# A change to a kernel

A Trainium2 kernel in Tile. Each change is traced through the code before it is run; then its result is given, and at the end why.

## The inputs

From the reference program:

~~~python
kernel_name = 'mk_decoder_postln_d1_seqx_r4_93de76'
~~~

The reference program's inputs, by name, type and shape:

~~~text
x: float32 [8, 256, 512]
ctx_2048: float32 [8, 256, 512]
L0_attn_Wq: float32 [512, 512]
L0_attn_Wk: float32 [512, 512]
L0_attn_Wv: float32 [512, 512]
L0_attn_Wo: float32 [512, 512]
L0_attn_Wdown: float32 [32, 32]
L0_attn_Wup: float32 [32, 32]
L0_xattn_decay: float32 [1, 16, 1]
L0_ffn_gate_cp: float32 [8134]
L0_ffn_up_cp: float32 [8134]
L0_ffn_down_cp: float32 [8134]
~~~

## The kernel

This version passes the check below.

~~~python
from contextlib import ExitStack
import numpy as np
import concourse.bass as bass
import concourse.tile as tile
from concourse import mybir
from concourse.masks import make_identity
from concourse._compat import with_exitstack
F32 = mybir.dt.float32
U32 = mybir.dt.uint32
AF = mybir.ActivationFunctionType
ALU = mybir.AluOpType
AX = mybir.AxisListType
PSUM = bass.MemoryType.PSUM
P = 128
B, T, D = 8, 256, 512
NH, DH = 16, 32
NT = B * T
DC = D // P
INTER = 2048
NCTRL = INTER * D * 10 // 1289
EPS = 1e-5
GT = 512
NG = NT // GT
TC = GT // P
ND = 4
NTILE = INTER // P
NSUM = 8
NSEG = 4
ROT = 244
WIN = 11
STEP, SPAN = 8, 129
RAW = 4 * WIN
K2 = 64
CH = 64
BASE = (
    (0, 0, 0, 0),
    (1, 1, 2, 1),
    (3, 3, 4, 4),
    (5, 5, 6, 6),
    (7, 7, 8, 8),
    (9, 9, 10, 9),
    (12, 11, 12, 11),
    (13, 13, 13, 13),
)
ALONE = (1070, 1135, 1477, 2003, 2025, 2047)
F32_MAX = float(np.finfo(np.float32).max)
def ffn_plan():
    n = INTER * D
    t = np.linspace(0.0, NCTRL - 1.0, n, dtype=np.float64)
    step = (NCTRL - 1.0) / (n - 1.0)
    period = (n - 1.0) / (NCTRL - 1.0)
    piece = np.clip(np.floor(t).astype(np.int64), 0, NCTRL - 2)
    first = (-(float(INTER) * np.arange(D))) % period
    first[first == 0] = period
    order = np.roll(np.argsort(first, kind="stable"), -ROT)
    outs, bounds = [], []
    exact = np.full(INTER, -1)
    for d in range(ND):
        rows = order[d * P : (d + 1) * P]
        lead = first[rows[0]]
        at = first[rows] + np.where(first[rows] < lead - 1e-9, period, 0.0)
        wins = []
        for j in range(-1, 18):
            b = np.clip(np.ceil(at + period * j - 1e-9).astype(int), 0, INTER)
            if b.max() > 0 and b.min() < INTER:
                wins.append((b.min(), b.max()))
                exact[b.min() : b.max()] = d
        outs.append(rows)
        bounds.append(wins)
    copies, perm = [], []
    for d in range(ND):
        todo = sorted(int(h) for h in outs[d])
        runs = []
        for r in range(26):
            m = [h for h in todo if h % 26 == r]
            while m:
                c = 1
                while c < len(m) and m[c] == m[0] + 26 * c:
                    c += 1
                runs.append((m[0], c))
                m = m[c:]
        runs.sort(key=lambda x: (x[1], x[0] // 26, x[0]))
        while runs:
            h0, c = runs.pop(0)
            best = []
            for nxt in [x for x in runs if x[1] == c]:
                dr, chain = nxt[0] - h0, [nxt]
                while (h0 + dr * (len(chain) + 1), c) in runs:
                    chain.append((h0 + dr * (len(chain) + 1), c))
                if len(chain) > len(best):
                    best = chain
            for x in best:
                runs.remove(x)
            dr = best[0][0] - h0 if best else 0
            copies.append((len(perm), h0, len(best) + 1, dr, c))
            for a in range(len(best) + 1):
                perm += [h0 + dr * a + 26 * m for m in range(c)]
        outs[d] = np.array(perm[d * P :])
    kg = piece.reshape(INTER, D)
    knots = [np.flatnonzero(np.diff(kg[i])) + 1 for i in range(INTER)]
    lows = [min(max(STEP * t - 1, 0), SPAN - WIN) for t in range(NTILE)]
    lows = [[a + SPAN * s for s in range(4)] for a in lows]
    may = [[t for t in range(NTILE) if all(any(a <= b <= a + WIN for a in lows[t]) for b in k)] for k in knots]
    segs = []
    for wins in bounds:
        edges = [0] + [x for w in wins for x in w] + [INTER]
        segs.append([(edges[2 * s], edges[2 * s + 1]) for s in range(len(wins) + 1)])
    seg_of = [
        np.array([next(s for s, (a, b) in enumerate(segs[d] + [(0, INTER)]) if a <= i < b) for i in range(INTER)])
        for d in range(ND)
    ]
    def covers(u, d):
        return range(BASE[u][d], BASE[u][d] + NSEG - (u == 0))
    def sums_for(i, d):
        if i in ALONE:
            return [0]
        return [u for u in range(NSUM) if all(e == d or seg_of[e][i] in covers(u, e) for e in range(ND))]
    room = P // ND // NSUM
    held = {(t, d, u): [] for t in range(NTILE) for d in range(ND) for u in range(NSUM)}
    choices = [
        [(t, d, u) for t in may[i] for d in ((exact[i],) if exact[i] >= 0 else range(ND)) for u in sums_for(i, d)]
        for i in range(INTER)
    ]
    def place(i, seen):
        for k in choices[i]:
            if k in seen:
                continue
            seen.add(k)
            if len(held[k]) < room:
                held[k].append(i)
                return True
            for other in list(held[k]):
                if any(k2 not in seen for k2 in choices[other]):
                    held[k].remove(other)
                    if place(other, seen):
                        held[k].append(i)
                        return True
                    held[k].append(other)
        return False
    for i in sorted(range(INTER), key=lambda i: len(choices[i])):
        assert place(i, set())
    def nodes(a, b):
        x = np.arange(a, b, dtype=np.float64)
        if b - a <= 4:
            at = np.concatenate([x, np.full(4 - len(x), float(a))])
            return at, np.eye(max(len(x), 1), 4)[: len(x)]
        at = (a + b - 1) / 2.0 - (b - 1 - a) / 2.0 * np.cos(np.pi * (np.arange(4) + 0.5) / 4)
        f = np.ones((len(x), 4))
        for k in range(4):
            for m in range(4):
                if m != k:
                    f[:, k] *= (x - at[m]) / (at[k] - at[m])
        return at, f
    def taps(sample, k):
        f = sample * step - k
        b = np.stack(
            [
                -0.5 * f + f**2 - 0.5 * f**3,
                1.0 - 2.5 * f**2 + 1.5 * f**3,
                0.5 * f + 2.0 * f**2 - 1.5 * f**3,
                -0.5 * f**2 + 0.5 * f**3,
            ]
        )
        return b, np.stack([np.clip(k + a, 0, NCTRL - 1) for a in (-1, 0, 1, 2)])
    parts = [
        np.array([sorted(held[t, d, u])[m] for d in range(ND) for m in range(room) for u in range(NSUM)])
        for t in range(NTILE)
    ]
    up_b = np.zeros((4, P, INTER // 2))
    up_i = np.zeros((4, P, INTER // 2), np.int64)
    mom = np.zeros((P, DC, 2, 64))
    for t in range(NTILE):
        places = [(np.arange(WIN)[:, None] + np.array(lows[t], dtype=np.float64)).reshape(-1)]
        inside = []
        edges = [0] + [x for a in lows[t] for x in (a, min(a + WIN, D))] + [D]
        for s in range(5):
            a, b = edges[2 * s], edges[2 * s + 1]
            inside.append(min(a, D - 1))
            at = np.full(4, float(inside[-1]))
            if b > a:
                at, f = nodes(a, b)
                for c in (s - 1, s):
                    lo, hi = max(a, c * P), min(b, (c + 1) * P)
                    if 0 <= c < DC and lo < hi:
                        mom[lo - c * P : hi - c * P, c, s - c, t :: NTILE] = f[lo - a : hi - a]
                assert a >= (s - 1) * P and b <= (s + 1) * P
            places.append(at)
        places = np.concatenate(places)
        rows = parts[t][None, :]
        within = np.concatenate([np.minimum(places[:RAW], D - 1).astype(int), np.repeat(inside, 4)])[:, None]
        b, i = taps(rows * D + places[:, None], piece[rows * D + within])
        b = b * (places < D)[None, :, None]
        at = slice(t % 2 * K2, (t % 2 + 1) * K2), slice(t // 2 * P, (t // 2 + 1) * P)
        up_b[:, at[0], at[1]], up_i[:, at[0], at[1]] = b, i
    fact = [[nodes(a, b) if b > a else (np.full(4, float(min(a, INTER - 1))), None) for a, b in s] for s in segs]
    dn_b = np.zeros((4, P, (NTILE + ND) * P))
    dn_i = np.zeros((4, P, (NTILE + ND) * P), np.int64)
    sums = np.zeros((P, NTILE, K2))
    alone = {}
    for t in range(NTILE):
        rows = parts[t]
        for d in range(ND):
            q = slice(d * 32, (d + 1) * 32)
            sample = outs[d][None, :] * INTER + rows[q, None]
            dn_b[:, q, t * P : (t + 1) * P], dn_i[:, q, t * P : (t + 1) * P] = taps(sample, piece[sample])
        for p, i in enumerate(rows):
            u = p % NSUM
            r = t % NSUM + NSUM * (p // NSUM)
            for d in range(ND):
                if d == p // 32:
                    continue
                s = seg_of[d][i]
                if i in ALONE:
                    free = [s for s in range(NSEG) if s not in covers(0, d) or segs[d][s][0] == segs[d][s][1]]
                    taken = alone.setdefault(d, [])
                    taken.append(i)
                    x = free[(len(taken) - 1) // 4] * 4 + (len(taken) - 1) % 4
                    sums[r, t // NSUM * NSUM + u, x * ND + d] = 1.0
                else:
                    x = (s - BASE[u][d]) * 4 + np.arange(4)
                    sums[r, t // NSUM * NSUM + u, x * ND + d] = fact[d][s][1][i - segs[d][s][0]]
    for u in range(NSUM):
        for d in range(ND):
            col = slice((NTILE + d) * P, (NTILE + d + 1) * P)
            for s in range(NSEG):
                a, b = segs[d][BASE[u][d] + s]
                at, inner = fact[d][BASE[u][d] + s][0], np.full(4, min(a, INTER - 1))
                if u == 0 and (s not in covers(0, d) or a == b):
                    at, inner = np.zeros(4), np.zeros(4, np.int64)
                    for k in range(min(4, len(alone[d]))):
                        at[k] = inner[k] = alone[d].pop(0)
                r = ((u % 2 * 16 + s * 4 + np.arange(4)) * 4 + u // 2)[:, None]
                c = np.arange(col.start, col.stop)[None, :]
                inner = piece[outs[d][None, :] * INTER + inner[:, None]]
                dn_b[:, r, c], dn_i[:, r, c] = taps(outs[d][None, :] * INTER + at[:, None], inner)
    assert not any(alone.values())
    return lows, mom, up_b, up_i, dn_b, dn_i, sums, copies, perm
def chunked(*parts):
    return np.ascontiguousarray(np.stack([a.reshape(4, P, -1, CH).transpose(2, 1, 0, 3) for a in parts], 2))
def blocks(a):
    o = np.zeros((P, P), np.float32)
    for j in range(0, P, DH):
        o[j : j + DH, j : j + DH] = a
    return o
class Ordered:
    class Engine:
        def __init__(self, tc, engine):
            self.tc, self.engine = tc, engine
        def __getattr__(self, name):
            f = getattr(self.engine, name)
            return lambda *a, **k: self.tc.keep_in_program_order(f(*a, **k))
    def __init__(self, tc):
        for name in ("tensor", "vector", "scalar", "gpsimd", "sync"):
            setattr(self, name, self.Engine(tc, getattr(tc.nc, name)))
@with_exitstack
def decoder_kernel(ctx: ExitStack, tc: tile.TileContext, x, xT, ctxT, wq, wkT, wvT, woT, wdownT, wup, decay, up_taps, down_taps, mom_f, sum_f, out, plan):
    nc = tc.nc
    scale = 1.0 / float(np.sqrt(DH))
    lows, copies = plan
    const = ctx.enter_context(tc.tile_pool(name="const", bufs=1, side="left"))
    small = ctx.enter_context(tc.tile_pool(name="small", bufs=4, side="left"))
    rows = ctx.enter_context(tc.tile_pool(name="rows", bufs=6, side="left"))
    ps_big = ctx.enter_context(tc.tile_pool(name="ps_big", bufs=4, space=PSUM))
    ps_mm = ctx.enter_context(tc.tile_pool(name="ps_mm", bufs=4, space=PSUM))
    ident = const.tile([P, P], F32, name="ident")
    make_identity(nc, ident)
    neghalf = const.tile([P, 4], F32, name="neghalf")
    nc.gpsimd.memset(neghalf, -0.5)
    x2 = const.tile([P, NT // P, D], F32, name="x2")
    wg = const.tile([P, INTER // 2], F32, name="wg")
    wu = const.tile([P, INTER // 2], F32, name="wu")
    wd = const.tile([P, (NTILE + ND) * P], F32, name="wd")
    done = ExitStack()
    last = done.enter_context(tc.tile_pool(name="last", bufs=1, side="right"))
    mid = ExitStack()
    att = mid.enter_context(tc.tile_pool(name="att", bufs=1, side="right"))
    first = ExitStack()
    early = first.enter_context(tc.tile_pool(name="early", bufs=1, side="right"))
    nc = Ordered(tc)
    units, chains = [], []
    def slot():
        for c in list(chains):
            if next(c, c) is c:
                chains.remove(c)
    def fill(n):
        for i in range(n):
            if units:
                next(units[0][1])
                units[0][2] -= 1
                if not units[0][2]:
                    units.pop(0)
            if i % 2:
                slot()
                some_taps()
    def norm_plain(h, s, o):
        nm = small.tile([P, 1], F32, tag="nm", name="nm")
        nc.vector.tensor_scalar(nm, s, -1.0 / D, None, ALU.mult)
        yield
        ss = small.tile([P, 1], F32, tag="ss", name="ss")
        nc.scalar.activation(o, h, AF.Square, bias=nm, accum_out=ss)
        yield
        va = small.tile([P, 1], F32, tag="va", name="va")
        nc.gpsimd.tensor_scalar(va, ss, 1.0 / D, EPS, ALU.mult, ALU.add)
        rs = small.tile([P, 1], F32, tag="rs", name="rs")
        nc.gpsimd.tensor_tensor(rs, va, neghalf[:, 0:1], ALU.pow)
        yield
        nc.vector.tensor_scalar(o, h, nm, rs, ALU.add, ALU.mult)
    def norm_wide(h, s, o):
        nm = small.tile([P, 1], F32, tag="nm", name="nm")
        nc.vector.tensor_scalar(nm, s, -1.0 / D, None, ALU.mult)
        mx = small.tile([P, 1], F32, tag="mx", name="mx")
        nc.vector.tensor_reduce(mx, h, AX.X, ALU.max, apply_absolute_value=True)
        yield
        nc.vector.tensor_scalar(mx, mx, 1.0, None, ALU.max)
        c = small.tile([P, 1], F32, tag="c", name="c")
        nc.vector.reciprocal(c, mx)
        nmc = small.tile([P, 1], F32, tag="nmc", name="nmc")
        nc.vector.tensor_tensor(nmc, nm, c, ALU.mult)
        ce = small.tile([P, 1], F32, tag="ce", name="ce")
        nc.vector.tensor_scalar(ce, c, c, EPS, ALU.mult, ALU.mult)
        t = small.tile([P, 1], F32, tag="t", name="t")
        nc.vector.tensor_scalar(t, mx, 2.0**-70, None, ALU.mult)
        yield
        ss = small.tile([P, 1], F32, tag="ss", name="ss")
        nc.scalar.activation(o, h, AF.Square, bias=nmc, scale=c, accum_out=ss)
        yield
        va = small.tile([P, 1], F32, tag="va", name="va")
        nc.vector.tensor_scalar(va, ss, 1.0 / D, ce, ALU.mult, ALU.add)
        rs = small.tile([P, 1], F32, tag="rs", name="rs")
        nc.gpsimd.tensor_tensor(rs, va, neghalf[:, 0:1], ALU.pow)
        tt = small.tile([P, 1], F32, tag="tt", name="tt")
        nc.vector.tensor_scalar(tt, t, t, ss, ALU.mult, ALU.mult)
        ok = small.tile([P, 1], F32, tag="ok", name="ok")
        nc.vector.tensor_scalar(ok, tt, F32_MAX * 2.0**-140, c, ALU.is_le, ALU.mult)
        yield
        rc = small.tile([P, 1], F32, tag="rc", name="rc")
        nc.vector.tensor_tensor(rc, rs, ok, ALU.mult)
        nc.vector.tensor_scalar(o, h, nm, rc, ALU.add, ALU.mult)
    folded, qkvs, rs, sums, xs, yTs = {}, {}, {}, {}, {}, {}
    def taps():
        todo = [(up_taps, s, (wg, wu)) for s in range(INTER // 2 // CH)]
        todo += [(down_taps, s, (wd,)) for s in range(wd.shape[1] // CH)]
        loaded = []
        for at in range(len(todo) + 1):
            if at < len(todo):
                src, s, ws = todo[at]
                c = att.tile([P, 3, 4, CH], F32, tag="taps", name="taps", bufs=2)
                nc.sync.dma_start(out=c[:, : len(ws) + 1], in_=src[s])
                loaded.append(c)
            if at:
                _, s, ws = todo[at - 1]
                c = loaded.pop(0)
                for j, w in enumerate(ws):
                    c4 = c[:, j + 1]
                    nc.gpsimd.tensor_tensor(c4, c4, c[:, 0], ALU.mult)
                    nc.gpsimd.tensor_tensor(c4[:, 0:2, :], c4[:, 0:2, :], c4[:, 2:4, :], ALU.add)
                    nc.gpsimd.tensor_tensor(w[:, s * CH : (s + 1) * CH], c4[:, 0, :], c4[:, 1, :], ALU.add)
            yield
    def some_taps():
        made[0] += 0.62
        while made[0] >= 1:
            made[0] -= 1
            next(weights, None)
    weights, made = taps(), [0]
    def group_tiles(g):
        pool, tag = (att, "odd") if g % 2 else (early, "even")
        return [pool.tile([P, DC, GT], F32, tag=f"{n}_{tag}", name=f"{n}_g") for n in "qkv"]
    def load_x(g):
        xT_g = early.tile([P, DC, GT], F32, tag="xT", name="xT_g")
        nc.sync.dma_start(out=xT_g, in_=xT[:, g * GT : (g + 1) * GT].rearrange("(c p) t -> p c t", p=P))
        return xT_g
    def evict_qkv(g, name, m, ps):
        o = qkvs[g]["qkv".index(name)][:, m, :]
        if name == "q":
            nc.scalar.mul(o, ps, scale)
        elif name == "k":
            nc.vector.tensor_copy(o, ps)
        else:
            nc.scalar.copy(o, ps)
    def project(g, name, m, xT_g):
        ps = ps_mm.tile([P, GT], F32, tag="mm", name=f"ps_{name}")
        for c in range(DC):
            if name == "v":
                lhsT, rhs = xT_g[:, c, m * P : (m + 1) * P], folded[name][:, c, :]
            else:
                lhsT, rhs = folded[name][:, c, m * P : (m + 1) * P], xT_g[:, c, :]
            nc.tensor.matmul(ps, lhsT=lhsT, rhs=rhs, start=(c == 0), stop=(c == DC - 1))
            if c < DC - 1:
                yield
        evict_qkv(g, name, m, ps)
        yield
    def projections(g, xT_g):
        qkvs[g] = group_tiles(g)
        return [[name, project(g, name, m, xT_g), DC] for name in "qkv" for m in range(DC)]
    def recur(n):
        r = last.tile([P, DC, T], F32, tag="r", name="r", bufs=2)
        nc.sync.dma_start(out=r, in_=ctxT[:, n * T : (n + 1) * T].rearrange("(c p) t -> p c t", p=P))
        rs[n] = r
        yield
        yield
        nc.gpsimd.tensor_tensor(r, r, r, ALU.mult)
        yield
        yield
        for ch in range(DC):
            nc.vector.tensor_tensor_scan(
                r[:, ch, :], dec[:, ch : ch + 1].to_broadcast([P, T]), r[:, ch, :], 0.0, ALU.mult, ALU.add
            )
            yield
    def scores(s):
        g, bb, quad = steps[s]
        qT, kT, _ = qkvs[g]
        t0 = bb * T
        sc = [ps_big.tile([P, 2, T], F32, tag="big", name="sc") for _ in range(4)]
        for qc in range(2):
            for j in range(4):
                at = slice(j * DH, (j + 1) * DH)
                nc.tensor.matmul(
                    sc[j][:, qc, :],
                    lhsT=qT[at, quad, t0 + qc * P : t0 + (qc + 1) * P],
                    rhs=kT[at, quad, t0 : t0 + T],
                    start=True,
                    stop=True,
                )
        return sc
    def exponentials(s, j, sc):
        g, bb, quad = steps[s]
        n = g * 2 + bb
        if n not in sums:
            sums[n] = small.tile([P, 2, NH], F32, tag="sums", name="sums")
        h = quad * 4 + j
        nmax = small.tile([P, 2], F32, tag="nmax", name="nmax")
        nc.vector.tensor_reduce(nmax, sc, AX.X, ALU.max, negate=True)
        e = att.tile([P, 2, T], F32, tag="e", name="e", bufs=6)
        for qc in range(2):
            nc.scalar.activation(
                e[:, qc, :], sc[:, qc, :], AF.Exp, bias=nmax[:, qc : qc + 1], accum_out=sums[n][:, qc, h : h + 1]
            )
        return e
    def transposed(e):
        tr = ps_mm.tile([P, 2, T], F32, tag="mm", name="tr_e")
        for kc in range(2):
            for qc in range(2):
                nc.tensor.transpose(tr[:, kc, qc * P : (qc + 1) * P], e[:, qc, kc * P : (kc + 1) * P], ident)
        return tr
    def evicted(tr, copy):
        eT = att.tile([P, 2, T], F32, tag="eT", name="eT", bufs=4)
        copy(eT, tr)
        return eT
    def weighted(s, eTs, av):
        g, bb, quad = steps[s]
        v_g = qkvs[g][2]
        for kc in range(2):
            for j in range(4):
                h = quad * 4 + j
                nc.tensor.matmul(
                    av[j * DH : (j + 1) * DH, quad % 2, :],
                    lhsT=v_g[:, bb * 2 + kc, h * DH : (h + 1) * DH],
                    rhs=eTs[j][:, kc, :],
                    start=(kc == 0),
                    stop=(kc == 1),
                )
    def load_rows(n):
        xs[n] = []
        for qc in range(2):
            x_t = rows.tile([P, D], F32, tag="row", name="x_t")
            r0 = (n * 2 + qc) * P
            nc.sync.dma_start(out=x_t, in_=x[r0 : r0 + P, :])
            xs[n].append(x_t)
    def output(n, qc):
        ps = ps_mm.tile([P, D], F32, tag="mm", name="ps_o")
        for c in range(DC):
            nc.tensor.matmul(
                ps,
                lhsT=yTs[n][c // 2][:, c % 2, qc * P : (qc + 1) * P],
                rhs=w_o[:, c, :],
                start=(c == 0),
                stop=(c == DC - 1),
            )
            if c < DC - 1:
                yield
        h1 = rows.tile([P, D], F32, tag="row", name="h1")
        s1 = small.tile([P, 1], F32, tag="s1", name="s1")
        nc.vector.scalar_tensor_tensor(h1, ps, 1.0, xs[n][qc], ALU.mult, ALU.add, accum_out=s1)
        chains.append(norms(n, qc, h1, s1))
        yield
    def norms(n, qc, h1, s1):
        x1 = rows.tile([P, D], F32, tag="row", name="x1")
        yield from norm_plain(h1, s1, x1)
        tr = ps_mm.tile([P, D], F32, tag="mm", name="tr_r")
        for c in range(DC):
            nc.tensor.transpose(tr[:, c * P : (c + 1) * P], rs[n][:, c, qc * P : (qc + 1) * P], ident)
        yield
        h2 = rows.tile([P, D], F32, tag="row", name="h2")
        s2 = small.tile([P, 1], F32, tag="s2", name="s2")
        nc.vector.scalar_tensor_tensor(h2, tr, 1.0, x1, ALU.add, ALU.mult, accum_out=s2)
        yield from norm_wide(h2, s2, x2[:, n * 2 + qc, :])
    bd_down = early.tile([P, P], F32, name="bd_down")
    bd_up = early.tile([P, P], F32, name="bd_up")
    dec = const.tile([P, DC], F32, name="dec")
    bd_qk = early.tile([P, P], F32, name="bd_qk")
    bd_vo = early.tile([P, P], F32, name="bd_vo")
    w_q = early.tile([P, DC, D], F32, name="w_q")
    w_k = early.tile([P, DC, D], F32, name="w_k")
    w_v = early.tile([P, DC, D], F32, name="w_v")
    w_o = last.tile([P, DC, D], F32, name="w_o")
    folded.update(q=w_q, k=w_k, v=w_v)
    xT_g = early.tile([P, DC, GT], F32, tag="xT", name="xT_g")
    for c in range(DC):
        nc.sync.dma_start(out=w_k[:, c, :], in_=wkT[c * P : (c + 1) * P, :])
        nc.scalar.dma_start(out=xT_g[:, c, :], in_=xT[c * P : (c + 1) * P, 0:GT])
    nc.scalar.dma_start(out=bd_down, in_=wdownT)
    nc.scalar.dma_start(out=bd_up, in_=wup)
    nc.scalar.dma_start(out=dec, in_=decay)
    raw_q = att.tile([P, DC, D], F32, tag="q_odd", name="raw_q")
    nc.sync.dma_start(out=raw_q, in_=wq.rearrange("(c p) i -> p c i", p=P))
    nc.sync.dma_start(out=w_v, in_=wvT.rearrange("(c p) i -> p c i", p=P))
    raw_o = att.tile([P, DC, D], F32, tag="k_odd", name="raw_o")
    nc.sync.dma_start(out=raw_o, in_=woT.rearrange("(c p) i -> p c i", p=P))
    NQ = NH // 4
    steps = [(g, bb, quad) for g in range(NG) for bb in range(GT // T) for quad in range(NQ)]
    qkvs[0] = group_tiles(0)
    ks = [ps_big.tile([P, GT], F32, tag="big", name="ps_k0") for _ in range(DC)]
    for c in range(DC):
        for m in range(DC):
            nc.tensor.matmul(
                ks[m], lhsT=w_k[:, c, m * P : (m + 1) * P], rhs=xT_g[:, c, :], start=(c == 0), stop=(c == DC - 1)
            )
    ps = ps_mm.tile([P, 2, P], F32, tag="mm", name="ps_bd")
    nc.tensor.matmul(ps[:, 0, :], lhsT=bd_down, rhs=bd_down, start=True, stop=True)
    nc.tensor.matmul(ps[:, 1, :], lhsT=bd_up, rhs=bd_down, start=True, stop=True)
    nc.vector.tensor_copy(bd_qk, ps[:, 0, :])
    nc.scalar.copy(bd_vo, ps[:, 1, :])
    for m in range(DC):
        evict_qkv(0, "k", m, ks[m])
    for m in range(DC):
        ps = ps_mm.tile([P, D], F32, tag="mm", name="ps_wq")
        for o in range(DC):
            nc.tensor.matmul(
                ps[:, o * P : (o + 1) * P], lhsT=raw_q[:, o, m * P : (m + 1) * P], rhs=bd_qk, start=True, stop=True
            )
        (nc.vector.tensor_copy if m % 2 else nc.scalar.copy)(w_q[:, m, :], ps)
    for name in "qv":
        for m in range(DC):
            for _ in project(0, name, m, xT_g):
                pass
    xT_g = load_x(1)
    chains.append(recur(0))
    sc = scores(0)
    es = [exponentials(0, j, sc[j]) for j in range(4)]
    for m in range(DC):
        ps = ps_mm.tile([P, D], F32, tag="mm", name="ps_wo")
        nc.tensor.matmul(ps, lhsT=bd_vo, rhs=raw_o[:, m, :], start=True, stop=True)
        (nc.vector.tensor_copy if m % 2 else nc.scalar.copy)(w_o[:, m, :], ps)
    slot()
    ffn = {}
    def open_inputs():
        pool = ctx.enter_context(tc.tile_pool(name="inputs", bufs=1, side="left"))
        ffn["pool"] = pool
        ffn["mom"] = mid.enter_context(tc.tile_pool(name="mom", bufs=1, side="right"))
        ffn["dram"] = ctx.enter_context(tc.tile_pool(name="dram", bufs=2, space=bass.MemoryType.DRAM))
        ffn["mf"] = pool.tile([P, DC, 2, K2], F32, name="mf")
        nc.sync.dma_start(out=ffn["mf"], in_=mom_f)
    xgs = {}
    def inputs(b):
        pool, mf = ffn["pool"], ffn["mf"]
        xt = pool.tile([P, DC, GT], F32, tag="x2T", name="x2T")
        xd = ffn["dram"].tile([4 * SPAN, GT], F32, tag="xd", name="xd")
        md = ffn["dram"].tile([1, 20 * NTILE, GT], F32, tag="md", name="md")
        xg = pool.tile([P, NTILE // 2, GT], F32, tag="xg", name="xg", bufs=2)
        xgs[b] = xg
        for c in range(DC):
            tr = ps_mm.tile([P, GT], F32, tag="mm", name="tr_x2")
            for t in range(TC):
                nc.tensor.transpose(tr[:, t * P : (t + 1) * P], x2[:, b * TC + t, c * P : (c + 1) * P], ident)
            (nc.vector.tensor_copy if c % 2 else nc.scalar.copy)(xt[:, c, :], tr)
            nc.gpsimd.dma_start(out=xd[c : 4 * (P - 1 - c) + c + 1 : 4, :], in_=xt[c:, c, :])
            if c:
                row = 4 * (SPAN - c) + c - 1
                nc.sync.dma_start(out=xd[row : row + 4 * c - 3 : 4, :], in_=xt[:c, c, :])
            yield
        past = SPAN * ND - D
        nc.sync.dma_start(out=xd[4 * (SPAN - past) + 3 :: 4, :], in_=xt[:past, 0, :])
        for h, odd, n, j0 in ((0, 0, NTILE // 2 - 1, 1), (1, NTILE - 1, NTILE // 2 - 1, 0)):
            for t, m, j in ((odd, 1, odd // 2), (2 * j0 + h, n, j0)):
                step = 4 * (lows[t + 2][0] - lows[t][0]) if m > 1 else 0
                from_ = bass.AP(xd.tensor, xd.offset + 4 * lows[t][0] * GT, [[GT, RAW], [step * GT, m], [1, GT]])
                nc.sync.dma_start(out=xg[h * K2 : h * K2 + RAW, j : j + m, :], in_=from_)
        mo = ffn["mom"].tile([P, ND, GT], F32, tag="fin", name="mom")
        ps = {}
        for c in range(DC):
            for s in (c, c + 1):
                if s // 2 not in ps:
                    ps[s // 2] = ps_mm.tile([P, GT], F32, tag="mm", name="ps_mom")
                at = slice(s % 2 * K2, (s % 2 + 1) * K2)
                nc.tensor.matmul(
                    ps[s // 2][at, :],
                    lhsT=mf[:, c, s - c, :],
                    rhs=xt[:, c, :],
                    start=(s == c + 1 or c == 0),
                    stop=(s == c or c == DC - 1),
                )
            if c == 1:
                nc.vector.tensor_copy(mo[:, 0, :], ps[0])
            if c == DC - 1:
                nc.vector.tensor_copy(mo[:, 1, :], ps[1])
                nc.scalar.copy(mo[:K2, 2, :], ps[2][:K2, :])
                nc.gpsimd.dma_start(out=md[:, : 2 * P].rearrange("h (c p) t -> (h p) c t", p=P), in_=mo[:, :2, :])
                nc.gpsimd.dma_start(out=md[0, 2 * P :], in_=mo[:K2, 2, :])
                for h in range(2):
                    to = h * K2 + RAW
                    from_ = bass.AP(md.tensor, md.offset + h * GT, [[NTILE * GT, 20], [2 * GT, NTILE // 2], [1, GT]])
                    nc.sync.dma_start(out=xg[to : to + 20], in_=from_)
            yield
    pending = None
    for s, (g, bb, quad) in enumerate(steps):
        n = g * 2 + bb
        if quad == 0 and bb == 0:
            if g + 1 < NG:
                units += projections(g + 1, xT_g)
            else:
                first.close()
                open_inputs()
                units += [["i", inputs(0), 2 * DC], ["i", inputs(1), 2 * DC]]
        if quad == 0 and n:
            load_rows(n - 1)
            o = [["o", output(n - 1, qc), DC] for qc in range(2)]
            if bb and g + 1 < NG:
                units[1:1] = o[:1]
                units.append(o[1])
            else:
                units[1:1] = o
            chains.append(recur(n))
        more = s + 1 < len(steps)
        if more and steps[s + 1][0] != g:
            while any(u[0] != "o" for u in units):
                fill(4)
            if g + 2 < NG:
                xT_g = load_x(g + 2)
        if more:
            sc = scores(s + 1)
        after = []
        def ahead(j):
            if more:
                after.append(exponentials(s + 1, j, sc[j]))
        if quad % 2:
            rec = small.tile([P, 2, 8], F32, tag="rec", name="rec")
            nc.vector.reciprocal(rec, sums[n][:, :, quad // 2 * 8 : quad // 2 * 8 + 8])
            wide = att.tile([P, 2, 8, DH], F32, tag="wide", name="wide")
            nc.vector.tensor_copy(wide, rec.unsqueeze(3).to_broadcast([P, 2, 8, DH]))
        tr0 = transposed(es[0])
        ahead(0)
        eTs = [evicted(tr0, nc.vector.tensor_copy)]
        tr1 = transposed(es[1])
        tr2 = transposed(es[2])
        if pending is not None:
            y, av = pending
            nc.vector.tensor_tensor(y, av, y, ALU.mult)
            pending = None
        eTs.append(evicted(tr1, nc.scalar.copy))
        ahead(1)
        eTs.append(evicted(tr2, nc.vector.tensor_copy))
        fill(2)
        tr3 = transposed(es[3])
        ahead(2)
        eTs.append(evicted(tr3, nc.scalar.copy))
        ahead(3)
        fill(6 if g + 1 < NG else 2)
        if quad % 2:
            tr = ps_mm.tile([P, 2, T], F32, tag="mm", name="tr_rec")
            for q in range(2):
                for qc in range(2):
                    nc.tensor.transpose(
                        tr[:, q, qc * P : (qc + 1) * P],
                        wide[:, qc, q * 4 : q * 4 + 4, :].rearrange("p h r -> p (h r)"),
                        ident,
                    )
            y = last.tile([P, 2, T], F32, tag="yT", name="yT", bufs=4)
            nc.scalar.copy(y, tr)
            yTs.setdefault(n, []).append(y)
        else:
            av = ps_mm.tile([P, 2, T], F32, tag="mm", name="av")
        weighted(s, eTs, av)
        if quad % 2:
            pending = y, av
        es = after
    y, av = pending
    nc.vector.tensor_tensor(y, av, y, ALU.mult)
    nc.scalar.activation(neghalf[:, 3:4], neghalf[:, 2:3], AF.Silu)
    for _ in weights:
        pass
    mid.close()
    load_rows(NG * 2 - 1)
    units += [["o", output(NG * 2 - 1, qc), DC] for qc in range(2)]
    work = ctx.enter_context(tc.tile_pool(name="work", bufs=2, side="left"))
    sf = work.tile([P, NTILE, K2], F32, name="sf", bufs=1)
    nc.sync.dma_start(out=sf, in_=sum_f)
    made[0] = -1e9
    inters, ys, sorted_, xps, nats = {}, {}, {}, {}, {}
    def gate_up(b, j):
        pgs, pus = [], []
        for w, pool, tag, to in ((wg, ps_mm, "mm", pgs), (wu, ps_big, "big", pus)):
            for h in range(2):
                at = slice(h * K2, (h + 1) * K2)
                ps = pool.tile([P, GT], F32, tag=tag, name="pg" if w is wg else "pu")
                nc.tensor.matmul(ps, lhsT=w[at, j * P : (j + 1) * P], rhs=xgs[b][at, j, :], start=True, stop=True)
                to.append(ps)
        for h in range(2):
            sg = work.tile([P, GT], F32, tag="sg", name="sg")
            nc.scalar.activation(sg, pgs[h], AF.Silu)
            inter = work.tile([P, GT], F32, tag="inter", name="inter", bufs=NTILE)
            nc.vector.tensor_tensor(inter, pus[h], sg, ALU.mult)
            inters[b, 2 * j + h] = inter
    def gather(b, t):
        g, r = t // NSUM, t % NSUM
        if not r:
            nats[b, g] = work.tile([P, NSUM, GT], F32, tag=f"nat{g}", name="nat", bufs=1)
        nc.sync.dma_start(out=nats[b, g][r::NSUM], in_=inters[b, t])
    def exact(b, t):
        if t == 0:
            ys[b] = [ps_big.tile([P, GT], F32, tag="big", name=f"y{d}") for d in range(ND)]
        for d in range(ND):
            q = slice(d * 32, (d + 1) * 32)
            nc.tensor.matmul(
                ys[b][d], lhsT=wd[q, t * P : (t + 1) * P], rhs=inters[b, t][q, :], start=(t == 0), stop=False
            )
    def into_sums(b, v):
        if v == 0:
            sorted_[b] = late.tile([P, ND, GT], F32, tag="fin", name="fin")
        acc = ps_mm.tile([P, GT], F32, tag="mm", name="ps_s")
        for g in range(NTILE // NSUM):
            for a in range(2):
                u = 2 * v + a
                nc.tensor.matmul(
                    acc[a * K2 : (a + 1) * K2, :],
                    lhsT=sf[:, g * NSUM + u, :],
                    rhs=nats[b, g][:, u, :],
                    start=(g == 0),
                    stop=(g == NTILE // NSUM - 1),
                )
        o = work.tile([P, GT], F32, tag="inter", name="sum", bufs=NTILE)
        (nc.vector.tensor_copy if v % 2 else nc.scalar.copy)(o, acc)
        nc.sync.dma_start(out=sorted_[b][v::ND], in_=o)
    def finish(b):
        y = late.tile([P, ND, GT], F32, tag="ys", name="ys")
        for d in range(ND):
            nc.tensor.matmul(
                ys[b][d],
                lhsT=wd[:, (NTILE + d) * P : (NTILE + d + 1) * P],
                rhs=sorted_[b][:, d, :],
                start=False,
                stop=True,
            )
            (nc.vector.tensor_copy if d % 2 else nc.scalar.copy)(y[:, d, :], ys[b][d])
        ys[b] = y
    def outcome(b, t):
        tr = ps_mm.tile([P, D], F32, tag="mm", name="tr_y")
        for d in range(ND):
            nc.tensor.transpose(tr[:, d * P : (d + 1) * P], ys[b][:, d, t * P : (t + 1) * P], ident)
        yield
        h3 = rows.tile([P, D], F32, tag="row", name="h3")
        s3 = small.tile([P, 1], F32, tag="s3", name="s3")
        nc.vector.scalar_tensor_tensor(h3, tr, 1.0, xps[b][:, t, :], ALU.mult, ALU.add, accum_out=s3)
        o = rows.tile([P, D], F32, tag="row", name="o")
        yield from norm_plain(h3, s3, o)
        r0 = (b * TC + t) * P
        nc.sync.dma_start(out=out[r0 : r0 + P, :], in_=o)
    def residual(b):
        xp = late.tile([P, TC, D], F32, tag="x2p", name="x2p")
        xps[b] = xp
        i = 0
        for at, h0, n, dr, m in copies:
            for a in range(n):
                nc.gpsimd.tensor_copy(
                    xp[:, :, at + a * m : at + (a + 1) * m],
                    x2[:, b * TC : (b + 1) * TC, h0 + dr * a : h0 + dr * a + 26 * (m - 1) + 1 : 26],
                )
                i += 1
                if i % 6 == 0:
                    yield
    def settle():
        while chains:
            slot()
    for b in range(NG):
        for j in range(NTILE // 2):
            gate_up(b, j)
            gather(b, 2 * j)
            gather(b, 2 * j + 1)
            if b:
                slot()
        if b == 0:
            fill(2 * DC)
        if 0 < b < NG - 1:
            units.append(["i", inputs(b + 1), 2 * DC])
        fill(4)
        for t in range(NTILE):
            exact(b, t)
            if b and t in (5, 6, 7, 8):
                chains.append(outcome(b - 1, t - 5))
            slot()
            if b == 0 and t < 5:
                slot()
            if b == 0 and t == 4:
                settle()
                done.close()
                late = ffn["mom"] = ctx.enter_context(tc.tile_pool(name="late", bufs=1, side="right"))
            if t in (2, 3, 4, 5):
                fill(1)
            if t == 9:
                settle()
                chains.append(residual(b))
                for v in range(NSUM // 2):
                    into_sums(b, v)
        assert not units
        finish(b)
    for t in range(TC):
        chains.append(outcome(NG - 1, t))
        slot()
    settle()
    mid.close()
def kernel(
    x,
    ctx_2048,
    L0_attn_Wq,
    L0_attn_Wk,
    L0_attn_Wv,
    L0_attn_Wo,
    L0_attn_Wdown,
    L0_attn_Wup,
    L0_xattn_decay,
    L0_ffn_gate_cp,
    L0_ffn_up_cp,
    L0_ffn_down_cp,
):
    import concourse.bacc as bacc
    from concourse.bass_utils import run_bass_kernel_spmd
    x = np.asarray(x).reshape(NT, D)
    lows, mom, up_b, up_i, dn_b, dn_i, sums, copies, perm = ffn_plan()
    pad = np.zeros((4, P, -dn_b.shape[2] % CH))
    dn_b, dn_i = np.concatenate([dn_b, pad], 2), np.concatenate([dn_i, pad.astype(np.int64)], 2)
    ins = {
        "x": x,
        "xT": x.T,
        "ctxT": np.asarray(ctx_2048).reshape(NT, D).T,
        "wq": L0_attn_Wq,
        "wkT": np.asarray(L0_attn_Wk).T,
        "wvT": np.asarray(L0_attn_Wv).T,
        "woT": np.asarray(L0_attn_Wo).T,
        "wdownT": blocks(np.asarray(L0_attn_Wdown).T),
        "wup": blocks(L0_attn_Wup),
        "decay": np.repeat(np.asarray(L0_xattn_decay).reshape(NH), DH).reshape(DC, P).T,
        "up_taps": chunked(up_b.astype(np.float32), np.asarray(L0_ffn_gate_cp)[up_i], np.asarray(L0_ffn_up_cp)[up_i]),
        "down_taps": chunked(dn_b.astype(np.float32), np.asarray(L0_ffn_down_cp)[dn_i]),
        "mom_f": mom.astype(np.float32),
        "sum_f": sums.astype(np.float32),
    }
    nc = bacc.Bacc("TRN2", target_bir_lowering=False, num_devices=1)
    arrays, args = {}, []
    for name, a in ins.items():
        a = np.ascontiguousarray(a)
        arrays[f"in_{name}"] = a
        args.append(nc.dram_tensor(f"in_{name}", a.shape, mybir.dt.from_np(a.dtype), kind="ExternalInput").ap())
    args.append(nc.dram_tensor("out_0", (NT, D), F32, kind="ExternalOutput").ap())
    with tile.TileContext(nc) as tc:
        decoder_kernel(tc, *args, (lows, copies))
    r = run_bass_kernel_spmd(nc, [arrays], core_ids=[0])
    return r.results[0]["out_0"][:, np.argsort(perm)].reshape(B, T, D)
~~~

## The check

Each version is built for the chip and then run in the instruction-level simulator with its race detector on. The run must end, and the outputs must be finite and agree with the reference within bounds. A version can fail by a data race, a semaphore race, a deadlock, NaN or inf, wrong values, a read of memory that it has not written, or a refusal by the build. The simulator fills memory that was never written with NaN and refuses most reads of bytes that still belong to an earlier tile. Tile gives a tile its slot at its first write; tiles of one tag take their slots in the order in which the code first writes them, while other ready work may be reordered; a deadlock over slots is found when the kernel is built.

## Change 1, to the kernel above

~~~diff
--- before.py
+++ after.py
@@ -752,6 +752,32 @@
             )
             (nc.vector.tensor_copy if d % 2 else nc.scalar.copy)(y[:, d, :], ys[b][d])
         ys[b] = y
+    def last_finish(b):
+        y = late.tile([P, ND, GT], F32, tag="ys", name="ys")
+        acc, ys[b] = ys[b], y
+        chain = [outcome(b, t) for t in range(TC)]
+        def close(d, h):
+            at = slice(h * T, (h + 1) * T)
+            nc.tensor.matmul(
+                acc[d][:, at],
+                lhsT=wd[:, (NTILE + d) * P : (NTILE + d + 1) * P],
+                rhs=sorted_[b][:, d, at],
+                start=False,
+                stop=True,
+            )
+            (nc.vector.tensor_copy if d % 2 else nc.scalar.copy)(y[:, d, at], acc[d][:, at])
+        def on(*ts):
+            for t in ts:
+                next(chain[t], None)
+        for d in range(ND):
+            close(d, 0)
+        close(0, 1)
+        close(1, 1)
+        on(0)
+        close(2, 1)
+        on(0, 1, 0)
+        close(3, 1)
+        on(2, 3, 0, 1, 1, 2, 1, 2, 3, 2, 3, 3, 0, 1, 2, 3)
     def outcome(b, t):
         tr = ps_mm.tile([P, D], F32, tag="mm", name="tr_y")
         for d in range(ND):
@@ -811,11 +837,11 @@
                 for v in range(NSUM // 2):
                     into_sums(b, v)
         assert not units
-        finish(b)
-    for t in range(TC):
-        chains.append(outcome(NG - 1, t))
-        slot()
-    settle()
+        if b == NG - 1:
+            settle()
+            last_finish(b)
+        else:
+            finish(b)
     mid.close()
 def kernel(
     x,
~~~

### Trace

1. The diff, hunk by hunk.
- Hunk 1 adds `last_finish(b)`. It allocates `y` (pool `late`, tag "ys", [128, 4, 512] fp32), renames the four `ps_big` accumulators to `acc`, builds four `outcome` generators, and closes each accumulator in two column halves of T = 256. It touches `wd`, `sorted_[3]`, ps_mm tag "mm", rows tag "row" (bufs 6), and small tags s3, nm, ss, va, rs (bufs 4).
- Hunk 2 calls `settle()` then `last_finish(3)` for b = 3. It removes the trailing `chains.append(outcome(NG - 1, t))` loop and the final `settle()`.

2. Names. `acc, ys[b] = ys[b], y` evaluates the right side first, so `acc` holds the PSUM list y0..y3 and `ys[3]` is the SBUF tile. The generators are lazy, so `ys[b]` and `xps[b]` are looked up at the first `next`. `xps[3]` is set in `residual(3)`, appended at t = 9; the new `settle()` traces all its copies before `last_finish`. Who wrote `sorted_[3]`? `into_sums(3, v)` for v = 0..3 at t = 9 writes `sorted_[b][v::ND]`, together all 128 partitions and all 512 columns.

3. Shapes. GT = 512 = 2T, so h = 0 covers columns 0:256 and h = 1 covers 256:512. lhsT `wd[:, (16+d)*128 : (17+d)*128]` is [128, 128], ending at column 2560 = (NTILE + ND) * P for d = 3. rhs is [128, 256] in SBUF; the output is [128, 256] fp32, bytes 0..1023 or 1024..2047 of one bank. The copies run on VectorE or ScalarE, both of which read PSUM, at 4-byte-aligned starts.

4. Accumulation flags. `exact` writes `ys[b][d]` over all 512 columns with `start=(t == 0), stop=False` for t = 0..15. That sets the written-bits on 128 partitions × 512 columns. `close(d, 0)` has `start=False, stop=True` and adds onto columns 0:256. Does `stop=True` on half 0 spoil half 1? The Trainium skill, page "PSUM — Partial Sum Buffer", states that last_mm acts like no flag and that bits stay set until the next first_mm matmul on that bank and quadrant. No `start=True` matmul reaches these banks in between: the transposes in `outcome` write "mm" tiles of ps_mm, which are live alongside `acc` and so sit in other banks. `close(d, 1)` therefore adds onto columns 256:512. The copy of half 0 between the two matmuls is a read in mid-group; the same page says engine accesses leave the bits alone and a synchronised mid-group read is allowed. Each column gets the 16 `exact` terms plus one closing term, as in `finish`.

5. Bank conflict. The copy of `acc[0][:, 0:256]` on ScalarE and the matmul into `acc[0][:, 256:512]` touch different bytes of one bank on all four quadrants. Can they overlap? Both accesses are on the same tile `acc[0]`, traced through `nc.scalar.copy` and `nc.tensor.matmul` under Tile, which serialises two engines' accesses to one bank within a tensor. The copy of half 0 is traced first, so `close(0, 1)` waits for it; no cycle arises, since that copy waits only on the earlier matmul `close(0, 0)` and on the "ys" slot. For one d both copies use the same engine, so no ScalarE and VectorE pair shares a bank.

6. The "ys" slot (bufs 1). The previous holder is y of b = 2, read by `outcome(2, 0..3)`, appended at t = 5..8 and drained by `settle()` at t = 9. All its readers precede the first write in `close(0, 0)`.

7. Are reads of `y` written first? `outcome(3, t)` transposes `ys[b][:, d, t*128:(t+1)*128]` for all four d at its first `next`.
- t = 0 (columns 0:128): first `next` after `close(1, 1)`; half 0 is written for d = 0..3.
- t = 1 (128:256): first `next` in `on(0, 1, 0)`; half 0 again.
- t = 2, 3 (256:512): first `next` in the last `on`, after `close(3, 1)`; all four halves 1 are written.
No unwritten byte is read.

8. Does each chain finish? `outcome` yields once, `norm_plain` three times, so five calls are needed: N1 transposes; N2 h3, s3, nm; N3 Square into o and ss; N4 va, rs on GpSimd; N5 the final `tensor_scalar` and the store. The call order is 0 | 0, 1, 0 | 2, 3, 0, 1, 1, 2, 1, 2, 3, 2, 3, 3, 0, 1, 2, 3.
- Chain 0: 1 + 2 + 2 = 5.
- Chain 1: 1 + 4 = 5.
- Chain 2: positions 1, 6, 8, 10, 15 of the last call, 5.
- Chain 3: positions 2, 9, 11, 12, 16, 5.
All four stores to `out` rows 1536..2047 are traced, so dropping the final `settle()` loses nothing; `chains` is empty by then.

9. Slots of "row" (6). First writes in order: h3_0 (0:N2), o_0 (0:N3), h3_1, o_1, h3_2, o_2, h3_3, o_3. Eight tiles, six slots. h3_0's last reader is `nc.vector.tensor_scalar(o, h, nm, rs, ...)` at 0:N5, and o_0's is the store at 0:N5. Both come at position 13 of the last `on`. Running that call:
- 2:N1, 3:N1, 0:N4: row tiles live: 2.
- 1:N2, 1:N3: 4.
- 2:N2 writes h3_2: 5. 1:N4. 2:N3 writes o_2: 6.
- 3:N2 (position 9) writes h3_3: the seventh tile.
No chain has reached N5 at that point, so no row tile is free.

10. Can the seventh write get a slot by reordering? h3_3 is written by `nc.vector.scalar_tensor_tensor(h3, tr, ...)` on VectorE. The earliest release is h3_0, which needs 0:N5, also on VectorE and traced four calls later. Since `nc = Ordered(tc)`, every engine call passes through `self.tc.keep_in_program_order(f(*a, **k))`, so VectorE's instructions are held in traced order. 0:N5 cannot move ahead of the h3_3 write. Every other live tile (o_0, h3_1, o_1, h3_2, o_2) is released only after an N5 VectorE instruction, each traced later than 3:N2. The h3_3 write waits for a slot, and every slot waits for an instruction queued behind it: a cycle.

11. Check against the removed code. There each `slot()` advanced all chains by one step: c0 N1; c0 N2, c1 N1; c0 N3, c1 N2, c2 N1; c0 N4, c1 N3, c2 N2, c3 N1; then c0 N5, c1 N4, c2 N3, c3 N2. Five row tiles are live before c0 N5, which frees two; o_2 and h3_3 follow. The old order fits in six; the new order asks for the seventh before any N5. The body of `keep_in_program_order` is not printed; the printed name and its use on every engine call carry step 10.

12. Remaining pools. "mm" (4): tr_y for t = 0..3 is four tiles, and earlier holders were released by copies traced in `into_sums`. Small tags s3, nm, ss, va, rs: four each against bufs 4. "big": no new tile. No new space is taken.

13. Weighing. The split accumulation, the bank ordering, the reads of `y` and the generator counts all close. The row pool does not: at 3:N2 a seventh live tile is requested from six slots while all releases lie behind it on VectorE, on every schedule. A deadlock over slots is found at build, before any simulation, so it is met first. The forecast is a deadlock.

Verdict before the run: it deadlocks (chance of passing: 5 in 100).

### Result

The version deadlocked.

~~~text
DeadlockException: Deadlock detected!
Tile h3_5822 (needed by I-5824, InstTensorScalarPtr from kernel.py::251) is waiting for a slot of tag 'row' of pool 'rows' (bufs=6); all of that tag's slots are held by h3_5773, h3_5802, h3_5810, o_5776, o_5805, o_5813.
If the tiles on a line above must be live at the same time, raise bufs= for their tag or give some of them another tag.
  line 889, in kernel: with tile.TileContext(nc) as tc:
~~~

## Trying a fix

Steps 9 and 10 found this fault. The message's `h3_5822` is the `h3` of chain 3 at 3:N2; its six holders, three `h3` and three `o`, are those of chains 0, 1 and 2 in pool `rows` (bufs=6), all unreleased before 0:N5.

~~~diff
--- before.py
+++ after.py
@@ -778,5 +778,5 @@
         on(0, 1, 0)
         close(3, 1)
-        on(2, 3, 0, 1, 1, 2, 1, 2, 3, 2, 3, 3, 0, 1, 2, 3)
+        on(2, 3, 0, 1, 1, 2, 1, 2, 0, 3, 2, 3, 3, 1, 2, 3)
     def outcome(b, t):
         tr = ps_mm.tile([P, D], F32, tag="mm", name="tr_y")
~~~

Chain 0 now makes its fifth call ninth, just before 3:N2. Six row tiles are live there; 0:N5 and its store release `h3_0` and `o_0`, which serve `h3_3` and `o_3`. Every chain still gets five calls, and no buffer is added, so space is unchanged. The waits point backwards on every engine. What remains is the split accumulation, which the deadlock kept from being simulated: half 1 adds after half 0 was closed and read. The written-bits support it, so passing is likely. Chance of passing: 88 in 100.

The patched version stopped with an error in the simulator.

~~~text
RuntimeError: I-5762: start=False matmul into y0_5539 outside an open accumulation group in that PSUM bank (none started, already stopped, or the data belongs to another group): missing start=True?
~~~

### A second try, on top of the first

The deadlock is gone; the build ends, and a fault it hid now shows in the simulator. The message names a `start=False` matmul into `y0_5539` outside an open group in that bank. `exact` opens the group of `y0` with `start=(t == 0)` and `stop=False`. `close(0, 0)` stops it over columns 0:256, and `close(0, 1)` comes back with `start=False` to the same bank, so I-5762 is likely that matmul. The line `stop=True` serves both halves, so d = 1, 2 and 3 carry the same slip. Step 4 took only the chip's written-bits into account, not the check on groups. A repair can make the stop the last matmul of each bank. `stop=(h == 1)` would leave a copy reading an open group; one closing matmul over 512 columns avoids that, while both evictions stay halved.

~~~diff
--- before.py
+++ after.py
@@ -759,11 +759,12 @@
         def close(d, h):
             at = slice(h * T, (h + 1) * T)
-            nc.tensor.matmul(
-                acc[d][:, at],
-                lhsT=wd[:, (NTILE + d) * P : (NTILE + d + 1) * P],
-                rhs=sorted_[b][:, d, at],
-                start=False,
-                stop=True,
-            )
+            if h == 0:
+                nc.tensor.matmul(
+                    acc[d],
+                    lhsT=wd[:, (NTILE + d) * P : (NTILE + d + 1) * P],
+                    rhs=sorted_[b][:, d, :],
+                    start=False,
+                    stop=True,
+                )
             (nc.vector.tensor_copy if d % 2 else nc.scalar.copy)(y[:, d, at], acc[d][:, at])
         def on(*ts):
~~~

Each bank now gets one closing matmul, with the shape and flags of the passing `finish`, and every copy reads a closed group. The copies of half 0 still come first for all d, and chains 0 and 1 still start before the last copy of half 1. Chains 2 and 3 transpose only after `close(3, 1)`. Slots and space are unchanged from the first try, which built. A later fault in the halved copies or the interleaved chains remains possible but unlikely. Chance of passing: 95 in 100.

The patched version passed the check.

The last run confirms that one closing matmul per bank ends the group error, and that the reordered `on` call fits six row slots; the patched version was not run on a chip. Both faults are cured for the check, and the program itself changes. Given up are the halved closing matmuls: each first eviction now follows a 512-column matmul. The halved evictions and early chains stay. `stop=(h == 1)`, which would leave a copy reading an open group, was not run here.

## Why change 1 failed

The slot rule comes from the code and the message: tag "row" has `bufs=6`, a tile takes its slot at its first write, and `Ordered` keeps each engine's calls in traced order. A write that asks for a seventh slot therefore needs a release that does not itself wait, through data or engine order, behind that write. Here every release needs an N5 instruction traced later on VectorE, the engine of the write. The first kernel has the same `outcome` lines. Its one-append-per-`slot()` stagger protected them, tracing chain 0's fifth step with five tiles live.

The second rule is the check's: for matmuls like these, which write all four quadrants, one with `start=False` needs a group still open in its PSUM bank, and `stop=True` closes it even when it covers only half the columns. `finish` kept to this with one closing matmul per bank. On trn2 the written-bits outlive `stop`, as the Trainium skill's page "PSUM — Partial Sum Buffer" states, so this second objection is the check's and not one that the chip raises.

On a chip. The build stops while the instructions are being ordered, so no program exists and nothing reaches a chip.

The trace in hindsight. Steps 9 and 10 decided the first failure and hold. Step 2 is false in one detail that does not touch the verdict: `xps[b]` is looked up at a chain's second `next`, after the `yield` that follows the transposes; only `ys[b]` is looked up at the first. The call counts of step 8 (five per chain) and the five live tiles of step 11 recount correctly.

Step 10 rested on the unprinted body of `keep_in_program_order`, as step 11 said; the deadlock agrees with that reading.

Step 4 answered for the chip's written-bits, but the first try's run refused the return to a stopped group, so its conclusion and the words of step 13 that the split accumulation closes fail for the check. The trace named no second fault, and this was one. The patched version runs the halved copies and the reads of `y` of step 7. It drops the second closing matmul, so the ordering that step 5 gives for it was not run to the end.

To carry over. When a change reorders the `next` calls of interleaved generator chains under enforced program order, count the live tiles of each tag at every first write against `bufs`. Where a write exceeds the count, check that some release does not wait behind it: an instruction that the release needs and that runs on the write's engine must be traced before the write, and one on another engine must not depend on the write. When a change splits the last matmul of an accumulation group, check also that `stop=True` stands only on that group's last matmul; a later group in the same bank may start and stop again.
